# Delta-rule recurrence: KS product for both value heads in one matmul, with new PSUM placement for KS and the state update

A Trainium2 kernel in raw Bass, reviewed for correctness before it was run.

## The reference

~~~python
import numpy as np
import jax
import jax.numpy as jnp
def _softmax(x, axis=-1):
    return jax.nn.softmax(x, axis=axis)
def _gelu(x):
    return jax.nn.gelu(x, approximate=True)
def _silu(x):
    return jax.nn.silu(x)
def _sigmoid(x):
    return jax.nn.sigmoid(x)
def _layernorm(x, axis=-1, eps=1e-05):
    m = jnp.mean(x, axis=axis, keepdims=True)
    v = jnp.var(x, axis=axis, keepdims=True)
    return (x - m) / jnp.sqrt(v + eps)
def _scatter_add(tgt, idx, src, axis=0):
    return tgt.at[idx].add(src)
def _segment_sum(src, seg, n):
    return jax.ops.segment_sum(src, seg, n)
kernel_name = 'mk_recurrent_d2_jaxref_r8_5a699d'
def setup_inputs(seed: int=0):
    np.random.seed(seed)
    _w = jnp.asarray
    def _L0_attn_setup():
        import math
        import jax, jax.numpy as jnp
        import numpy as np
        B, T, D = (2, 256, 256)
        NH, NKV = (32, 8)
        HD = D // NH
        key = jax.random.key(seed)
        kx, kq, kk, kv, ko = jax.random.split(key, 5)
        s = 1.0 / math.sqrt(D)
        return {'x': jax.random.normal(kx, (B, T, D), dtype=jnp.float32), 'wq': jax.random.normal(kq, (D, NH * HD), dtype=jnp.float32) * s, 'wk': jax.random.normal(kk, (D, NKV * HD), dtype=jnp.float32) * s, 'wv': jax.random.normal(kv, (D, NKV * HD), dtype=jnp.float32) * s, 'wo': jax.random.normal(ko, (NH * HD, D), dtype=jnp.float32) * s}
    _L0_attn_in = _L0_attn_setup()
    def _L0_ffn_setup():
        import jax, jax.numpy as jnp
        import numpy as np
        NUM_EXPERTS = 32
        TOP_K = 4
        HIDDEN = 256
        INTER = 96
        key = jax.random.key(seed)
        k1, k2, k3, k4 = jax.random.split(key, 4)
        hidden_states = jax.random.normal(k1, (4, 64, HIDDEN), dtype=jnp.float32)
        gate = jax.random.normal(k2, (HIDDEN, NUM_EXPERTS), dtype=jnp.float32) * 0.02
        gate_up_proj = jax.random.normal(k3, (NUM_EXPERTS, HIDDEN, 2 * INTER), dtype=jnp.float32) * 0.02
        down_proj = jax.random.normal(k4, (NUM_EXPERTS, INTER, HIDDEN), dtype=jnp.float32) * 0.02
        return {'hidden_states': hidden_states, 'gate': gate, 'gate_up_proj': gate_up_proj, 'down_proj': down_proj}
    _L0_ffn_in = _L0_ffn_setup()
    def _L1_attn_setup():
        import jax, jax.numpy as jnp
        import numpy as np
        NV, NK, DK, DV, KC = (32, 16, 128, 128, 4)
        EPS = 1e-06
        def _silu(x):
            return x * jax.nn.sigmoid(x)
        def _l2norm(x):
            return x * jax.lax.rsqrt(jnp.sum(x * x, axis=-1, keepdims=True) + EPS)
        def _gated_delta_rule(q, k, v, g, beta):
            tm = lambda x: jnp.moveaxis(x, 1, 0)
            B, T, H = (q.shape[0], q.shape[1], q.shape[2])
            S0 = jnp.zeros((B, H, q.shape[-1], v.shape[-1]), q.dtype)
            def step(S, xs):
                qt, kt, vt, gt, bt = xs
                S = S * jnp.exp(gt)[..., None, None]
                kS = jnp.einsum('bhk,bhkv->bhv', kt, S)
                S = S + bt[..., None, None] * kt[..., :, None] * (vt - kS)[..., None, :]
                o = jnp.einsum('bhk,bhkv->bhv', qt, S)
                return (S, o)
            _, o = jax.lax.scan(step, S0, (tm(q), tm(k), tm(v), tm(g), tm(beta)))
            return jnp.moveaxis(o, 0, 1)
        key = jax.random.key(seed)
        ks = jax.random.split(key, 10)
        B, T, D = (2, 512, 256)
        key_dim, value_dim = (NK * DK, NV * DV)
        conv_dim = 2 * key_dim + value_dim
        s = 0.02
        return {'hidden_states': jax.random.normal(ks[0], (B, T, D), jnp.float32), 'W_qkv': jax.random.normal(ks[1], (D, conv_dim), jnp.float32) * s, 'W_z': jax.random.normal(ks[2], (D, value_dim), jnp.float32) * s, 'W_b': jax.random.normal(ks[3], (D, NV), jnp.float32) * s, 'W_a': jax.random.normal(ks[4], (D, NV), jnp.float32) * s, 'conv_w': jax.random.normal(ks[5], (conv_dim, KC), jnp.float32) * 0.2, 'dt_bias': jnp.ones((NV,), jnp.float32), 'A_log': jnp.log(jax.random.uniform(ks[6], (NV,), jnp.float32, 0.5, 16.0)), 'norm_w': jnp.ones((DV,), jnp.float32), 'W_out': jax.random.normal(ks[7], (value_dim, D), jnp.float32) * s}
    _L1_attn_in = _L1_attn_setup()
    def _L1_ffn_setup():
        import jax, jax.numpy as jnp
        import numpy as np
        H = 256
        I = 176
        E = 8
        K = 2
        B, S = (2, 256)
        key = jax.random.key(seed)
        k0, k1, k2, k3, k4 = jax.random.split(key, 5)
        scale = 1.0 / np.sqrt(H)
        x = jax.random.normal(k0, (B, S, H), dtype=jnp.float32)
        Wr = jax.random.normal(k1, (H, E), dtype=jnp.float32) * scale
        Wg = jax.random.normal(k2, (E, H, I), dtype=jnp.float32) * scale
        Wu = jax.random.normal(k3, (E, H, I), dtype=jnp.float32) * scale
        Wd = jax.random.normal(k4, (E, I, H), dtype=jnp.float32) * (1.0 / np.sqrt(I))
        return {'x': x, 'Wr': Wr, 'Wg': Wg, 'Wu': Wu, 'Wd': Wd}
    _L1_ffn_in = _L1_ffn_setup()
    _d = {'L0_attn_x': _L0_attn_in['x'], 'L0_attn_wq': _L0_attn_in['wq'], 'L0_attn_wk': _L0_attn_in['wk'], 'L0_attn_wv': _L0_attn_in['wv'], 'L0_attn_wo': _L0_attn_in['wo'], 'L0_ffn_gate': _L0_ffn_in['gate'], 'L0_ffn_gate_up_proj': _L0_ffn_in['gate_up_proj'], 'L0_ffn_down_proj': _L0_ffn_in['down_proj'], 'L1_attn_W_qkv': _L1_attn_in['W_qkv'], 'L1_attn_W_z': _L1_attn_in['W_z'], 'L1_attn_W_b': _L1_attn_in['W_b'], 'L1_attn_W_a': _L1_attn_in['W_a'], 'L1_attn_conv_w': _L1_attn_in['conv_w'], 'L1_attn_dt_bias': _L1_attn_in['dt_bias'], 'L1_attn_A_log': _L1_attn_in['A_log'], 'L1_attn_norm_w': _L1_attn_in['norm_w'], 'L1_attn_W_out': _L1_attn_in['W_out'], 'L1_ffn_Wr': _L1_ffn_in['Wr'], 'L1_ffn_Wg': _L1_ffn_in['Wg'], 'L1_ffn_Wu': _L1_ffn_in['Wu'], 'L1_ffn_Wd': _L1_ffn_in['Wd']}
    _x0 = _d['L0_attn_x']
    _d['L0_attn_x'] = jax.random.normal(jax.random.fold_in(jax.random.key(seed), 1), (1, 1024, 256), dtype=_x0.dtype)
    del _x0
    return _d
def reference(L0_attn_x, L0_attn_wq, L0_attn_wk, L0_attn_wv, L0_attn_wo, L0_ffn_gate, L0_ffn_gate_up_proj, L0_ffn_down_proj, L1_attn_W_qkv, L1_attn_W_z, L1_attn_W_b, L1_attn_W_a, L1_attn_conv_w, L1_attn_dt_bias, L1_attn_A_log, L1_attn_norm_w, L1_attn_W_out, L1_ffn_Wr, L1_ffn_Wg, L1_ffn_Wu, L1_ffn_Wd):
    def _L0_attn_ref(x, wq, wk, wv, wo):
        import math
        import jax, jax.numpy as jnp
        import numpy as np
        B, T, D = (2, 256, 256)
        NH, NKV = (32, 8)
        HD = D // NH
        bsz, seqlen, _ = x.shape
        q = (x @ wq).reshape(bsz, seqlen, NH, HD).transpose(0, 2, 1, 3)
        k = (x @ wk).reshape(bsz, seqlen, NKV, HD).transpose(0, 2, 1, 3)
        v = (x @ wv).reshape(bsz, seqlen, NKV, HD).transpose(0, 2, 1, 3)
        rep = NH // NKV
        k = jnp.repeat(k, rep, axis=1)
        v = jnp.repeat(v, rep, axis=1)
        att = jnp.einsum('bhqd,bhkd->bhqk', q.astype(jnp.float32), k.astype(jnp.float32)) / math.sqrt(HD)
        mask = jnp.triu(jnp.ones((seqlen, seqlen), dtype=bool), k=1)
        att = jnp.where(mask[None, None, :, :], -jnp.inf, att)
        att = jax.nn.softmax(att, axis=-1)
        y = jnp.einsum('bhqk,bhkd->bhqd', att, v.astype(jnp.float32)).astype(q.dtype)
        y = y.transpose(0, 2, 1, 3).reshape(bsz, seqlen, NH * HD)
        return y @ wo
    def _L0_ffn_ref(hidden_states, gate, gate_up_proj, down_proj):
        import jax, jax.numpy as jnp
        import numpy as np
        NUM_EXPERTS = 32
        TOP_K = 4
        HIDDEN = 256
        INTER = 96
        batch_size = hidden_states.shape[0]
        x = hidden_states.reshape(-1, HIDDEN)
        num_tokens = x.shape[0]
        router_logits = jnp.einsum('TD,DE->TE', x, gate)
        routing_weights = jax.nn.softmax(router_logits.astype(jnp.float32), axis=-1)
        top_k_weights, top_k_indices = jax.lax.top_k(routing_weights, TOP_K)
        top_k_weights = top_k_weights / top_k_weights.sum(axis=-1, keepdims=True)
        top_k_weights = top_k_weights.astype(x.dtype)
        router_weights = jnp.zeros((num_tokens, NUM_EXPERTS), dtype=x.dtype)
        token_indices = jnp.broadcast_to(jnp.arange(num_tokens)[:, None], top_k_indices.shape)
        router_weights = router_weights.at[token_indices, top_k_indices].set(top_k_weights)
        gate_up = jnp.einsum('TD,EDF->TEF', x, gate_up_proj)
        g, u = jnp.split(gate_up, 2, axis=-1)
        gated = u * jax.nn.silu(g)
        next_states = jnp.einsum('TEF,EFD->TED', gated, down_proj)
        next_states = (next_states * router_weights[..., None]).sum(axis=1)
        return next_states.reshape(batch_size, -1, HIDDEN)
    def _L1_attn_ref(hidden_states, W_qkv, W_z, W_b, W_a, conv_w, dt_bias, A_log, norm_w, W_out):
        import jax, jax.numpy as jnp
        import numpy as np
        NV, NK, DK, DV, KC = (32, 16, 128, 128, 4)
        EPS = 1e-06
        def _silu(x):
            return x * jax.nn.sigmoid(x)
        def _l2norm(x):
            return x * jax.lax.rsqrt(jnp.sum(x * x, axis=-1, keepdims=True) + EPS)
        def _gated_delta_rule(q, k, v, g, beta):
            tm = lambda x: jnp.moveaxis(x, 1, 0)
            B, T, H = (q.shape[0], q.shape[1], q.shape[2])
            S0 = jnp.zeros((B, H, q.shape[-1], v.shape[-1]), q.dtype)
            def step(S, xs):
                qt, kt, vt, gt, bt = xs
                S = S * jnp.exp(gt)[..., None, None]
                kS = jnp.einsum('bhk,bhkv->bhv', kt, S)
                S = S + bt[..., None, None] * kt[..., :, None] * (vt - kS)[..., None, :]
                o = jnp.einsum('bhk,bhkv->bhv', qt, S)
                return (S, o)
            _, o = jax.lax.scan(step, S0, (tm(q), tm(k), tm(v), tm(g), tm(beta)))
            return jnp.moveaxis(o, 0, 1)
        B, T, D = hidden_states.shape
        key_dim, value_dim = (NK * DK, NV * DV)
        mixed = hidden_states @ W_qkv
        z = (hidden_states @ W_z).reshape(B, T, NV, DV)
        beta = jax.nn.sigmoid(hidden_states @ W_b)
        a = hidden_states @ W_a
        g = -jnp.exp(A_log) * jax.nn.softplus(a + dt_bias)
        xp = jnp.pad(mixed, ((0, 0), (KC - 1, 0), (0, 0)))
        conv = sum((xp[:, i:i + T, :] * conv_w[:, i] for i in range(KC)))
        mixed = _silu(conv)
        q, k, v = jnp.split(mixed, [key_dim, 2 * key_dim], axis=-1)
        q = q.reshape(B, T, NK, DK)
        k = k.reshape(B, T, NK, DK)
        v = v.reshape(B, T, NV, DV)
        rep = NV // NK
        q = jnp.repeat(q, rep, axis=2)
        k = jnp.repeat(k, rep, axis=2)
        q = _l2norm(q) * DK ** (-0.5)
        k = _l2norm(k)
        o = _gated_delta_rule(q, k, v, g, beta)
        var = jnp.mean(o * o, axis=-1, keepdims=True)
        o = o * jax.lax.rsqrt(var + 1e-06) * norm_w * _silu(z)
        return o.reshape(B, T, value_dim) @ W_out
    def _L1_ffn_ref(x, Wr, Wg, Wu, Wd):
        import jax, jax.numpy as jnp
        import numpy as np
        H = 256
        I = 176
        E = 8
        K = 2
        B, S = (2, 256)
        router_logits = jnp.einsum('bsh,he->bse', x, Wr)
        probs = jax.nn.softmax(router_logits.astype(jnp.float32), axis=-1)
        topk_w, topk_idx = jax.lax.top_k(probs, K)
        topk_w = topk_w / jnp.sum(topk_w, axis=-1, keepdims=True)
        onehot = jax.nn.one_hot(topk_idx, E, dtype=topk_w.dtype)
        combine = jnp.einsum('bsk,bske->bse', topk_w, onehot)
        g = jnp.einsum('bsh,ehi->besi', x, Wg)
        u = jnp.einsum('bsh,ehi->besi', x, Wu)
        h = jax.nn.silu(g) * u
        y = jnp.einsum('besi,eih->besh', h, Wd)
        out = jnp.einsum('bse,besh->bsh', combine.astype(x.dtype), y)
        return out
    x = L0_attn_x
    xn = _layernorm(x, axis=-1)
    s = _L0_attn_ref(xn, L0_attn_wq, L0_attn_wk, L0_attn_wv, L0_attn_wo)
    g = _silu(_L0_ffn_ref(xn, L0_ffn_gate, L0_ffn_gate_up_proj, L0_ffn_down_proj))
    x = x + s * g
    xn = _layernorm(x, axis=-1)
    s = _L1_attn_ref(xn, L1_attn_W_qkv, L1_attn_W_z, L1_attn_W_b, L1_attn_W_a, L1_attn_conv_w, L1_attn_dt_bias, L1_attn_A_log, L1_attn_norm_w, L1_attn_W_out)
    g = _silu(_L1_ffn_ref(xn, L1_ffn_Wr, L1_ffn_Wg, L1_ffn_Wu, L1_ffn_Wd))
    x = x + s * g
    return x
_drawn_inputs = setup_inputs
def setup_inputs(seed=0):
    import zlib
    import numpy as np
    out = dict(_drawn_inputs(seed))
    spreads = {'L1_attn_dt_bias': (1.0, 0.6), 'L1_attn_norm_w': (1.0, 0.6)}
    factors = {'L0_attn_wq': 8.0,
     'L0_attn_wk': 8.0,
     'L0_attn_wv': 8.0,
     'L0_attn_wo': 8.0,
     'L0_ffn_gate': 8.0,
     'L0_ffn_gate_up_proj': 8.0,
     'L0_ffn_down_proj': 8.0,
     'L1_attn_W_qkv': 4.528,
     'L1_attn_W_z': 4.567,
     'L1_attn_W_b': 8.0,
     'L1_attn_W_a': 8.0,
     'L1_attn_conv_w': 4.551,
     'L1_attn_A_log': 8.0,
     'L1_attn_W_out': 4.544,
     'L1_ffn_Wr': 5.241,
     'L1_ffn_Wg': 4.948,
     'L1_ffn_Wu': 4.63,
     'L1_ffn_Wd': 4.614}
    for name, (base, spread) in spreads.items():
        noise = np.random.default_rng([zlib.crc32(name.encode()), seed]).standard_normal(out[name].shape)
        drawn = base * np.exp(spread * noise) if base else spread * noise
        out[name] = jnp.asarray(drawn.astype(out[name].dtype))
    for name, factor in factors.items():
        out[name] = (out[name] * factor).astype(out[name].dtype)
    return out
~~~

## The kernel before

This version passed the check below.

Parts that the change does not touch are left out, as marked.

~~~python
from contextlib import ExitStack
import numpy as np
import concourse.bass as bass
from concourse import mybir
ALU = mybir.AluOpType
ACT = mybir.ActivationFunctionType
AX = mybir.AxisListType
F32 = mybir.dt.float32
BF16 = mybir.dt.bfloat16
I32 = mybir.dt.int32
P = 128
T, D = 1024, 256
NC = T // P
KT = D // P
HALF = 512
NH, NKV, HD = 32, 8, 8
REP = NH // NKV
E0, TOP0, F0 = 32, 4, 96
G0 = 4
TILES0 = G0 * F0 // P
E1, TOP1, F1 = 8, 2, 176
TILES1 = E1 * F1 // P
ESEL = 32
NV, NK, DK = 32, 16, 128
TAPS = 4
LEVELS = 7
UNITS = 2 * NC
NEG = -1e30
PAIRS = [(0, 0), (0, 1), (1, 0), (1, 1), (0, 2), (2, 0)]
QROWS = HD * len(PAIRS)
SCALE = float(HD) ** -0.5
LN_EPS = 1e-5
class Memory:
    pass
class Chain:
# ... lines 36 to 42 left out
    def link(self, instruction):
        self(instruction)
        self.wait()
def dve_layer_norm(dve, step, x, st, mv, xn, s_var, s_rstd, rstd):
    for c in range(NC):
        step(dve.bn_stats(st[:, c, :], x[:, c, :]))
# ... lines 49 to 69 left out
def dve_route(dve, step, logits, n_exp, k, rev, w, b, s_logit, s_exp, w3b, w3f):
# ... lines 71 to 92 left out
    step.link(dve.tensor_tensor(acc[:, :, 0:n_exp], pick[:, :, 0:n_exp], pr[:, :, 0:n_exp], ALU.mult))
    step.link(dve.tensor_reduce(r1[:, :], acc[:, :, 0:n_exp], AX.X, ALU.add))
    step.link(dve.reciprocal(r1[:, :], r1[:, :]))
    step.link(dve.tensor_tensor(acc[:, :, 0:n_exp], acc[:, :, 0:n_exp], col(r1), ALU.mult))
# ... lines 97 to 102 left out
def build(nc, x, w_attn, w_o, gate0, gu0, down0, w_conv, w_tap, w_z, w_out, w_ba, dt_bias, a_log, norm_w,
          router1, gu1, down1, out):
    with ExitStack() as ctx:
        m = Memory()
        def sb(name, shape, dt=F32):
            return ctx.enter_context(nc.sbuf_tensor(name, shape, dt))
        m.ps = ctx.enter_context(nc.psum_tensor("ps", [P, 8, HALF], F32))
# ... lines 110 to 123 left out
        m.yacc = sb("yacc", [P, NC, D])
        m.st = sb("bn_st", [P, NC, 6])
        m.mv = sb("bn_mv", [P, NC, 2])
        m.rstd = sb("rstd", [P, NC])
        with ExitStack() as l0:
            def sb0(name, shape, dt=F32):
                return l0.enter_context(nc.sbuf_tensor(name, shape, dt))
# ... lines 131 to 146 left out
        with ExitStack() as l1:
            m.sel1 = l1.enter_context(nc.sbuf_tensor("sel1", [P, E1 * F1], BF16))
            m.wT3 = l1.enter_context(nc.sbuf_tensor("l1_wT3", [P, T], BF16))
# ... lines 150 to 153 left out
def stage_inputs(nc, m, x, w_attn, w_o, gate0):
    with ExitStack() as ctx:
        def sb(name, shape, dt=F32):
            return ctx.enter_context(nc.sbuf_tensor(name, shape, dt))
        def sem(name):
            return ctx.enter_context(nc.semaphore(name))
        ps = m.ps
        NQ, NKC = NH * HD, NKV * HD
# ... lines 162 to 170 left out
        scratch_q = nc.dram_tensor("scratch_q", [3, NQ, T], BF16).ap()
        scratch_k = nc.dram_tensor("scratch_k", [3, NKC, T], BF16).ap()
# ... lines 173 to 242 left out
        def _(dve):
            step = Chain(dve, s_dve)
            dve.wait_ge(in_x, 16)
            dve_layer_norm(dve, step, m.x, m.st, m.mv, m.xn, s_var, s_rstd, m.rstd)
            step.wait()
            dve.memset(m.qst[:], 0.0).then_inc(s_zero, 1)
# ... lines 249 to 312 left out
def stage_moe0_and_maxima(nc, m, gu0, down0):
    PASSES = E0 // G0
    FW = G0 * F0
    SBANKS = REP * 12
    NJ = 2 * TILES0
    with ExitStack() as ctx:
        def sb(name, shape, dt=F32):
            return ctx.enter_context(nc.sbuf_tensor(name, shape, dt))
        def sem(name):
            return ctx.enter_context(nc.semaphore(name))
# ... lines 323 to 332 left out
        scratch_m = nc.dram_tensor("scratch_m", [3, NH, T], BF16).ap()
# ... lines 334 to 359 left out
        def _(pe):
            pe.sem_inc(s_gu, 1)
            pe.sem_inc(s_dn, 1)
            with pe.Fori(0, PASSES) as i:
                n_bank = 0
                order = [(hh, b) for hh in range(REP) for b in score_banks(hh)]
                def score_bank():
# ... lines 367 to 371 left out
                    mm = pe.matmul(ps[:, bank, 0:cols], m.qst[:, bass.ds(i * REP + hh, 1), qt * P:(qt + 1) * P],
                                   m.kst[:, bass.ds(i, 1), half * HALF:half * HALF + cols],
                                   start=True, stop=not diag)
                    if diag:
                        mm = pe.matmul(ps[:, bank, cols - P:cols], m.future[:], m.identb[:], start=False, stop=True)
                    mm.then_inc(s_sc, 1)
                    n_bank += 1
                pe.wait_ge(s_wgu, i * 16 + 16)
                for j in range(NJ):
# ... lines 381 to 394 left out
                    pe.matmul(ps[:, 4, :], m.sel0[0:3 * ESEL, bass.ds(i * FW + tile * P, P)], m.wT3[0:3 * ESEL, cols],
                              start=True, stop=True).then_inc(s_w, 1)
                    score_bank()
                pe.wait_ge(s_wd, i * 16 + 16)
# ... lines 399 to 428 left out
        def _(dve):
# ... lines 430 to 436 left out
            with dve.Fori(0, PASSES) as i:
# ... lines 438 to 446 left out
                def hidden(j):
# ... lines 448 to 450 left out
                    dve.scalar_tensor_tensor(out=gs[:, j % 2, :], in0=th[:, j % 2, :], scalar=1.0, in1=ps[:, 2 * (j % 2), :],
                                             op0=ALU.add, op1=ALU.mult).then_inc(s_gs, 1)
                    if j < NJ - 1:
                        maximum()
# ... lines 455 to 476 left out
                for c2 in range(NC // 2):
# ... lines 478 to 481 left out
                    dve.tensor_tensor(m.yacc[:, 2 * c2:2 * c2 + 2, :], m.yacc[:, 2 * c2:2 * c2 + 2, :],
                                      ps[:, 5 - c2 % 2, :].rearrange("p (c d) -> p c d", c=2), ALU.add).then_inc(s_y, 1)
                    maximum()
                assert n_bank == SBANKS
# ... lines 486 to 494 left out
def stage_attention(nc, m):
    with ExitStack() as ctx:
        def sb(name, shape, dt=F32):
            return ctx.enter_context(nc.sbuf_tensor(name, shape, dt))
        def sem(name):
            return ctx.enter_context(nc.semaphore(name))
# ... lines 501 to 512 left out
        UN = NC * REP
        @block.tensor
        def _(pe):
            pe.sem_inc(s_pv, 2)
            with pe.Fori(0, NKV) as i:
# ... lines 518 to 531 left out
                for kt in range(NC):
                    cols = T - kt * P
                    for h in range(REP):
# ... lines 535 to 538 left out
                        while done < cols:
                            w = min(HALF, cols - done)
                            mm = pe.matmul(ps[:, b0 + done // HALF, 0:w], m.kst[:, bass.ds(i, 1), kt * P:(kt + 1) * P],
                                           m.qst[:, bass.ds(i * REP + h, 1), kt * P + done:kt * P + done + w],
                                           start=True, stop=done > 0)
                            if done == 0:
                                mm = pe.matmul(ps[:, b0, 0:P], m.identb[:], m.future[:], start=False, stop=True)
                            done += w
                        mm.then_inc(s_sc, 1)
# ... lines 548 to 588 left out
        def _(dve):
# ... lines 590 to 603 left out
            dve.wait_ge(s_inv, 1)
            step.link(dve.scalar_tensor_tensor(out=m.yacc[:], in0=tanh_y, scalar=1.0, in1=m.yacc[:], op0=ALU.add, op1=ALU.mult))
            dve.wait_ge(s_s, 1)
            src = ps[:, 0:4, :].rearrange("p b (c d) -> p (b c) d", d=D)
            step.link(dve.scalar_tensor_tensor(out=m.yacc[:], in0=m.yacc[:], scalar=0.5, in1=src, op0=ALU.mult, op1=ALU.mult))
            step.link(dve.tensor_tensor(m.x[:], m.x[:], m.yacc[:], ALU.add))
def stage_store(nc, m, out):
    with ExitStack() as ctx:
        s_out = ctx.enter_context(nc.semaphore("out_stored"))
# ... lines 613 to 617 left out
def stage_l1_inputs(nc, m, router1, w_ba, dt_bias, a_log, norm_w, w_tap):
    with ExitStack() as ctx:
        def sb(name, shape, dt=F32):
            return ctx.enter_context(nc.sbuf_tensor("l1_" + name, shape, dt))
        def sem(name):
            return ctx.enter_context(nc.semaphore(name))
# ... lines 624 to 658 left out
        def _(pe):
# ... lines 660 to 674 left out
            gall = m.g[:, 0:NV, :].rearrange("p h c -> p (h c)")
            pe.matmul(ps[:, 6, 0:NV * NC], m.upto[:], gall, start=True, stop=True)
            pe.matmul(ps[:, 6, NV * NC:], m.after[:], gall, start=True, stop=True)
            pe.matmul(ps[:, 7, 0:NV * NC], m.ones[:], gall, start=True, stop=True).then_inc(s_gc, 1)
            pe.wait_ge(s_w3, 1)
            for c in range(NC):
# ... lines 681 to 699 left out
        def _(dve):
            step = Chain(dve, s_dve)
            dve_layer_norm(dve, step, m.x, m.st, m.mv, m.xn, s_var, s_rstd, m.rstd)
            dve.wait_ge(in_w, 96)
            step.link(dve.tensor_scalar(m.norm_w[:], nw[:], 0.5, None, ALU.mult))
# ... lines 705 to 710 left out
            step.link(dve.tensor_copy(beta, ba[:, 0:NV, :]))
            step.link(dve.tensor_tensor(za[:], ba[:, NV:, :], dtb[:].unsqueeze(2).broadcast_to(full), ALU.add))
            step.link(dve.scalar_tensor_tensor(out=sa[:], in0=za[:], scalar=-1.0, in1=za[:], op0=ALU.mult, op1=ALU.min))
            dve.sem_inc(s_ab, 1)
            dve.wait_ge(s_eab, 3)
            step.link(dve.tensor_scalar(beta, beta, 1.0, None, ALU.add))
            step.link(dve.reciprocal(beta, beta))
            step.link(dve.tensor_copy(m.beta[:, NV:, :], m.beta[:, 0:2, :]))
            step.link(dve.tensor_scalar(sa[:], ea[:], 2.0, None, ALU.add))
            step.link(dve.reciprocal(sa[:], sa[:]))
            step.link(dve.tensor_tensor(sa[:], sa[:], ea[:], ALU.mult))
            step.link(dve.tensor_tensor(s2[:], sa[:], sa[:], ALU.mult))
            step.link(dve.tensor_scalar(pol[:], s2[:], 1.0 / 15, 1.0 / 13, ALU.mult, ALU.add))
            for n in (11, 9, 7, 5, 3, 1):
                step.link(dve.tensor_tensor(pol[:], pol[:], s2[:], ALU.mult))
                step.link(dve.tensor_scalar(pol[:], pol[:], 1.0 / n, None, ALU.add))
            step.link(dve.scalar_tensor_tensor(out=pol[:], in0=pol[:], scalar=2.0, in1=sa[:], op0=ALU.mult, op1=ALU.mult))
            step.link(dve.scalar_tensor_tensor(out=pol[:], in0=za[:], scalar=0.0, in1=pol[:], op0=ALU.max, op1=ALU.add))
            step.link(dve.tensor_tensor(pol[:], pol[:], alg[:].unsqueeze(2).broadcast_to(full), ALU.mult))
            step.link(dve.tensor_scalar(g, pol[:], -1.0, -110.0, ALU.mult, ALU.max))
# ... lines 731 to 738 left out
def stage_moe1(nc, m, gu1, down1):
    with ExitStack() as ctx:
        def sb(name, shape, dt=F32):
            return ctx.enter_context(nc.sbuf_tensor("l1_" + name, shape, dt))
        def sem(name):
            return ctx.enter_context(nc.semaphore(name))
# ... lines 745 to 763 left out
        def _(pe):
            pe.sem_inc(s_gu, 1)
            pe.sem_inc(s_dn, 1)
            with pe.Fori(0, TILES1) as i:
                pe.wait_ge(s_wgu, i * 16 + 16)
                for half in range(2):
# ... lines 770 to 777 left out
                    pe.matmul(ps[:, 4 + 3 * half, :], m.sel1[0:3 * ESEL, bass.ds(i * P, P)], m.wT3[0:3 * ESEL, cols],
                              start=True, stop=True).then_inc(s_w, 1)
                pe.wait_ge(s_wd, i * 16 + 16)
                for c2 in range(NC // 2):
# ... lines 782 to 784 left out
                    for c in (2 * c2, 2 * c2 + 1):
                        mm = pe.matmul(ps[:, 5 + c2 % 2, (c % 2) * D:(c % 2 + 1) * D], hid[:, c * P:(c + 1) * P], wd[:],
                                       start=True, stop=True)
                    mm.then_inc(s_dn, 1)
        @block.scalar
# ... lines 790 to 796 left out
        def _(dve):
# ... lines 798 to 803 left out
            with dve.Fori(0, TILES1) as i:
                for half in range(2):
                    cols = slice(half * HALF, (half + 1) * HALF)
                    dve.wait_ge(s_th, i * 2 + half + 1)
                    dve.scalar_tensor_tensor(out=gs[:, half, :], in0=th[:, half, :], scalar=1.0, in1=ps[:, 2 * half, :],
                                             op0=ALU.add, op1=ALU.mult).then_inc(s_gs, 1)
                    dve.wait_ge(s_gs, i * 2 + half + 3)
                    dve.wait_ge(s_dn, i * 4 + 1)
# ... lines 812 to 816 left out
                for c2 in range(NC // 2):
                    dve.wait_ge(s_dn, i * 4 + c2 + 2)
                    dve.tensor_tensor(m.yacc[:, 2 * c2:2 * c2 + 2, :], m.yacc[:, 2 * c2:2 * c2 + 2, :],
                                      ps[:, 5 + c2 % 2, :].rearrange("p (c d) -> p c d", c=2), ALU.add).then_inc(s_y, 1)
BLK = 16
NB = P // BLK
FIRST = 4
DOUBLINGS = [(lv, e) for lv in range(FIRST, LEVELS) for e in range(2)]
ND = len(DOUBLINGS)
SUBS = 2 * BLK - 1
SUB_BANKS = [(0, (0, 1)), (1, (2, 3)), (2, (4, 5, 6)), (3, (7, 8, 9, 10, 11)), (4, (12, 13, 14))]
def stage_delta(nc, m, w_conv, w_z, w_out):
    with ExitStack() as ctx:
        def sb(name, shape, dt=F32):
            return ctx.enter_context(nc.sbuf_tensor(name, shape, dt))
        def sem(name):
            return ctx.enter_context(nc.semaphore(name))
# ... lines 834 to 840 left out
        thc = sb("tanh_conv", [P, T])
        kq = sb("kq", [P, NC, 2, P])
        sq = sb("squares", [P, 2, T])
        ss = sb("sumsq", [P, 2, NC])
# ... lines 845 to 847 left out
        NAMES = {n: i for i, n in enumerate(("a1", "a1_after", "egc_rq", "neg_egc", "etot"))}
        scal = sb("unit_scalars", [P, len(NAMES), 2, NC])
        knat = sb("k_nat", [P, NC, P])
        vnat = sb("v_nat", [P, 2, NC, P])
        gm_q = sb("gmask_Q", [P, 2, NC, P])
        e_p = sb("decay_P", [P, 2, NC, P])
# ... lines 854 to 864 left out
        xs = sb("X", [P, 2, NC, P // 2])
        st = sb("S", [P, 2, P])
        wsb = sb("W", [P, 2, 2, P])
        qs = sb("QS", [P, 2, 2, P])
        tz = sb("tanh_z", [P, 2 * P])
# ... lines 870 to 875 left out
        oT = m.xn[:].rearrange("p c d -> p (c d)").rearrange("p (e t) -> p e t", e=2)
        y = sb("y_delta", [P, NC, D])
        s_wc, s_wz, s_wo = sem("w_conv_in"), sem("w_z_in"), sem("w_out_in")
        s_pj, s_raw, s_conv, s_tc, s_cvd = (sem("projected"), sem("raw_copied"), sem("convolved"), sem("conv_tanh"),
                                            sem("conv_done"))
        s_taps, s_dconv, s_rn, s_irk = sem("taps_staged"), sem("tap_added"), sem("rsqrts_made"), sem("norms_made")
        s_sq, s_ss, s_sse, s_sc = sem("squared"), sem("sumsq_made"), sem("sumsq_eps"), sem("scalars_made")
        s_gm, s_kq, s_d, s_e, s_kk, s_u = (sem("gmask_made"), sem("kq_copied"), sem("D_made"), sem("E_made"), sem("kk_made"),
                                           sem("U_made"))
        s_u32, s_um, s_uc, s_rk, s_ch = sem("U32_copied"), sem("U32_masked"), sem("U16_made"), sem("rows_spread"), sem("chain")
        s_p0, s_p1 = sem("P_spread_0"), sem("P_spread_1")
        s_kt, s_kn, s_vn, s_qt, s_q = (sem("kv_transposed"), sem("k_nat_made"), sem("v_nat_made"), sem("P_transposed"),
                                       sem("Q_begun"))
        s_x, s_xt, s_y, s_yt, s_t, s_pt = (sem("X_made"), sem("X_taken"), sem("QX_made"), sem("QX_taken"), sem("Q_transposed"),
                                           sem("P_made"))
        s_ot, s_ote, s_op, s_ya = sem("o_transposed"), sem("oT_made"), sem("out_made"), sem("y_added")
        s_ks, s_qsm, s_r, s_w, s_wa, s_ws = (sem("KS_made"), sem("QS_made"), sem("R_made"), sem("W_made"), sem("Wa_made"),
                                             sem("Ws_made"))
        s_su, s_S, s_aw, s_qe, s_o = sem("S_update"), sem("S_made"), sem("AW_made"), sem("QS_scaled"), sem("O_made")
        s_zp, s_tz, s_zs, s_oz, s_var, s_rr, s_og = (sem("z_made"), sem("z_tanh"), sem("z_silu"), sem("oz_made"),
                                                     sem("o_var_made"), sem("o_rsqrt_made"), sem("og_made"))
        s_dve, s_pool, s_init, s_passed = sem("dve_steps"), sem("pool_steps"), sem("constants_made"), sem("pool_wait_passed")
        block = ctx.enter_context(nc.Block())
        def sc(name, e, c):
            return scal[:, NAMES[name], e, c:c + 1]
        def chunks(ap):
            return ap.rearrange("p c i -> p (c i)")
        KS_BANK, W_BANK = (0, 2), (1, 7)
        def two_banks(b):
            return ps[:, b:b + 2, :].rearrange("p b n -> p (b n)")
        def sub_columns(k):
            for bank, ks in SUB_BANKS:
                at = 0
                for q in ks:
                    if q == k:
                        return bank, at
                    at += UNITS * (BLK - 1 - q)
        @block.sync
        def _(sp):
            sp.dma_start(wc[:].rearrange("p k n -> p (k n)"), w_conv[0]).then_inc(s_wc, 16)
            sp.dma_start(wo[:].rearrange("p e n -> p (e n)"), w_out[0]).then_inc(s_wo, 16)
            with sp.Fori(0, NK) as i:
                sp.wait_ge(s_pj, i * 8 + 8)
                sp.dma_start(wc[:].rearrange("p k n -> p (k n)"), w_conv[bass.ds(i + 1, 1)].rearrange("i p n -> (i p) n")).then_inc(s_wc, 16)
                sp.wait_ge(s_zp, i * NC + 1)
                sp.dma_start(wz[:].rearrange("p k n -> p (k n)"), w_z[bass.ds(i, 1)].rearrange("i p n -> (i p) n")).then_inc(s_wz, 16)
                sp.wait_ge(s_op, i * 4 + 4)
                sp.dma_start(wo[:].rearrange("p e n -> p (e n)"), w_out[bass.ds(i, 1)].rearrange("i p n -> (i p) n")).then_inc(s_wo, 16)
        @block.tensor
        def _(pe):
            pe.sem_inc(s_zp, 1)
            def project(r, n):
                if n == 0:
                    pe.wait_ge(s_wc, r * 16 + 16)
                if n > 1:
# ... lines 931 to 935 left out
            def sum_squares(r):
                pe.wait_ge(s_sq, r * 2 + 2)
                pe.wait_ge(s_raw, r * 8 + 7)
                for n in range(2):
                    for c in range(NC):
                        mm = pe.matmul(ps[:, 6, n * NC + c:n * NC + c + 1], sq[:, n, c * P:(c + 1) * P], m.ones[:, 0:1],
                                       start=True, stop=True)
                mm.then_inc(s_ss, 1)
            def turn_outputs(i, n):
# ... lines 945 to 973 left out
            with pe.Fori(0, NK) as i:
                pe.wait_ge(s_gm, i + 1)
                for b in range(4):
                    if b == 3:
                        pe.wait_ge(s_o, i * NC + 1)
                    pe.matmul(ps[:, b, :], m.after[:], chunks(gm_q[:, b // 2, 4 * (b % 2):4 * (b % 2) + 4, :]),
                              start=True, stop=False)
                    mm = pe.matmul(ps[:, b, :], m.identb[:], m.future[:].unsqueeze(1).broadcast_to([P, 4, P]),
                                   start=False, stop=True)
                    mm.then_inc(s_d, 1)
                pe.wait_ge(s_kq, i + 1)
# ... lines 985 to 987 left out
                for b in range(4):
                    for c in (2 * b, 2 * b + 1):
                        mm = pe.matmul(ps[:, 4 + b, (c % 2) * 256:(c % 2 + 1) * 256], kq[:, c, 0, :],
                                       kq[:, c, :, :].rearrange("p a i -> p (a i)"), start=True, stop=True)
                    mm.then_inc(s_kk, 1)
                pe.wait_ge(s_e, i * 4 + 4)
# ... lines 994 to 1018 left out
                for bank, ks in SUB_BANKS:
                    for k in ks:
                        at, n = sub_columns(k)[1], BLK - 1 - k
                        mm = pe.matmul(ps[:, bank, at:at + UNITS * n], row[:, k, :], uc[:, :, k + 1:], start=True, stop=True)
                    mm.then_inc(s_rk, 1)
                for n in range(4):
# ... lines 1025 to 1031 left out
                for lv in range(FIRST, LEVELS):
                    s = 1 << lv
                    n0 = 2 * (lv - FIRST)
                    for e in range(2):
                        if lv > FIRST:
                            pe.wait_ge(s_yt, i * ND + n0 + e - 1)
                        for c in range(NC):
                            dst = ps[:, e, c * 64:(c + 1) * 64].rearrange("p (b s) -> p b s", s=s)
                            mm = pe.matmul(dst, u[:, e, c, :], gm_q[:, e, c, :].rearrange("p (b t s) -> p b t s", t=2, s=s)[:, :, 0, :],
                                           start=True, stop=True)
                        mm.then_inc(s_x, 1)
                    for e in range(2):
                        pe.wait_ge(s_xt, i * ND + n0 + e + 1)
                        if lv > FIRST:
                            pe.wait_ge(s_pt, i * ND + n0 + e - 1)
                        for c in range(NC):
                            mm = pe.matmul(ps[:, e, c * 64:(c + 1) * 64], e_p[:, e, c, :], xs[:, e, c, :], start=True, stop=True)
                        mm.then_inc(s_y, 1)
                    if lv < LEVELS - 1:
                        project(i + 1, 2 * (lv - FIRST) + 4)
                    else:
                        sum_squares(i + 1)
                    for e in range(2):
                        pe.wait_ge(s_yt, i * ND + n0 + e + 1)
                        for c in range(NC):
                            mm = pe.transpose(ps[:, 2 + 2 * e + c // 4, (c % 4) * P:(c % 4 + 1) * P], gm_q[:, e, c, :], m.ident[:])
                        mm.then_inc(s_t, 1)
                    if lv < LEVELS - 1:
                        project(i + 1, 2 * (lv - FIRST) + 5)
                pe.wait_ge(s_pt, i * ND + ND)
                for c in range(NC):
                    if c:
                        for e in range(2):
                            pe.wait_ge(s_S, i * 14 + 2 * c + e - 1)
                            pe.matmul(ps[:, KS_BANK[e], 0:P], kq[:, c, 0, :], st[:, e, :], start=True, stop=True).then_inc(s_ks, 1)
                        if c > 1:
                            pe.wait_ge(s_qe, i * 7 + c - 1)
                        pe.matmul(ps[:, 4, 0:256], kq[:, c, 1, :], st[:].rearrange("p e n -> p (e n)"),
                                  start=True, stop=True).then_inc(s_qsm, 1)
                    if c >= 4:
                        project_z(i, c, 5)
                    if c:
                        pe.wait_ge(s_wa, i * NC + c)
                    else:
                        pe.wait_ge(s_raw, i * 8 + 16)
                    for e in range(2):
                        if c:
                            pe.wait_ge(s_r, i * 14 + 2 * c + e - 1)
                        pe.matmul(ps[:, W_BANK[e], 0:P], e_p[:, e, c, :], vnat[:, e, c, :], start=True, stop=True).then_inc(s_w, 1)
                    if c < NC - 1:
                        for e in range(2):
                            pe.wait_ge(s_ws, i * 14 + 2 * c + e + 1)
                            pe.matmul(ps[:, KS_BANK[e], 0:P], knat[:, c, :], wsb[:, 1, e, :], start=True, stop=True).then_inc(s_su, 1)
                    if c:
                        pe.wait_ge(s_o, i * NC + c + 1)
                    pe.wait_ge(s_wa, i * NC + c + 1)
                    for e in range(2):
                        mm = pe.matmul(ps[:, 3, e * P:(e + 1) * P], att[:, e, c, :], wsb[:, 0, e, :], start=True, stop=True)
                    mm.then_inc(s_aw, 1)
            pe.wait_ge(s_o, NK * NC + 1)
            for n in range(4):
                turn_outputs(NK, n)
            for n in range(4):
                project_out(NK, n)
        @block.scalar
        def _(act):
            def copy_raw(r, n):
                act.wait_ge(s_pj, r * 8 + n + 1)
                if isinstance(r, int):
                    if n == 0:
                        act.wait_ge(s_init, 1)
                else:
                    act.wait_ge(s_conv, r * 4 + (n // 2) - 3)
                at = TAPS - 1 + (n % 2) * HALF
                nc.scalar.copy(raw[:, n // 2, at:at + HALF], ps[:, 6 + n % 2, :]).then_inc(s_raw, 1)
            def tanh_conv(r, t):
                act.wait_ge(s_conv, r * 4 + t + 1)
                if not (isinstance(r, int) and t == 0):
                    act.wait_ge(s_cvd, r * 4 + t)
                nc.scalar.activation(thc[:], cv[:, t, :], ACT.Tanh).then_inc(s_tc, 1)
# ... lines 1112 to 1115 left out
            def copy_kq(r):
                act.wait_ge(s_cvd, r * 4 + 2)
                for n in range(2):
                    op = nc.scalar.copy(kq[:, :, n, :], cv[:, 1 - n, :].rearrange("p (c i) -> p c i", i=P))
                op.then_inc(s_kq, 1)
            def variance(i, c):
# ... lines 1122 to 1141 left out
            with act.Fori(0, NK) as i:
# ... lines 1143 to 1146 left out
                act.wait_ge(s_kt, i * 3 + 1)
                nc.scalar.copy(chunks(knat[:]), two_banks(4)).then_inc(s_kn, 1)
                tanh_z(i, 1)
                act.wait_ge(s_u, i * 4 + 4)
# ... lines 1151 to 1177 left out
                for c in range(NC):
# ... lines 1179 to 1185 left out
                    for e in range(2):
                        act.wait_ge(s_w, i * 16 + 2 * c + e + 1)
                        if c < NC - 1:
                            act.wait_ge(s_ws, i * 14 + 2 * c + e + 1)
                        op = nc.scalar.activation(wsb[:, 0, e, :], ps[:, W_BANK[e], 0:P], ACT.Copy, scale=sc("a1", e, c))
                    op.then_inc(s_wa, 1)
                    if c >= 4:
# ... lines 1193 to 1204 left out
        def _(pool):
# ... lines 1206 to 1258 left out
            with pool.Fori(0, NK) as i:
# ... lines 1260 to 1277 left out
                passed()
                g.tensor_scalar(ro[:], var[:], 1.0 / DK, 1e-6, ALU.mult, ALU.add).then_inc(s_rr, 1)
                pool.wait_ge(s_rr, i * 2 + 3)
                g.tensor_tensor(ro[:], ro[:], m.minus_half[:, 0:1].unsqueeze(2).broadcast_to([P, NC, 2]), ALU.pow).then_inc(s_rr, 1)
# ... lines 1282 to 1285 left out
        def _(dve):
            step = Chain(dve, s_dve)
            def conv_op(r, t, k):
# ... lines 1289 to 1294 left out
                elif k < TAPS:
                    op = dve.scalar_tensor_tensor(out=cv[:, t, :], in0=raw[:, t, at:at + T], scalar=tap[:, t, at:at + 1],
                                                  in1=cv[:, t, :], op0=ALU.mult, op1=ALU.add)
                if k < TAPS - 1:
                    op.then_inc(s_dconv, 1)
# ... lines 1300 to 1302 left out
                else:
                    dve.wait_ge(s_tc, r * 4 + t + 1)
                    dve.scalar_tensor_tensor(out=cv[:, t, :], in0=thc[:], scalar=1.0, in1=cv[:, t, :],
                                             op0=ALU.add, op1=ALU.mult).then_inc(s_cvd, 1)
            def add_eps(r):
                dve.wait_ge(s_ss, r + 1)
                dve.tensor_scalar(ss[:].rearrange("p n c -> p (n c)"), ps[:, 6, 0:2 * NC], 1e-6, None, ALU.add).then_inc(s_sse, 1)
            def add_out(i, n):
                dve.wait_ge(s_op, i * 4 + n + 1)
                dve.tensor_tensor(y[:, 2 * n:2 * n + 2, :], y[:, 2 * n:2 * n + 2, :],
                                  ps[:, n % 2, :].rearrange("p (c d) -> p c d", c=2), ALU.add).then_inc(s_ya, 1)
            def silu_z(i, c):
                dve.wait_ge(s_tz, i * NC + c + 1)
                dve.wait_ge(s_oz, i * NC + c + 1)
                dve.scalar_tensor_tensor(out=zs[:, c, :], in0=tz[:], scalar=1.0, in1=ps[:, 2 + c % 2 if c < 4 else 5, 0:256],
                                         op0=ALU.add, op1=ALU.mult).then_inc(s_zs, 1)
            step.link(dve.memset(y[:], 0.0))
            dve.sem_inc(s_o, 1)
# ... lines 1321 to 1328 left out
            dve.wait_ge(s_init, 7)
            step.link(dve.tensor_reduce(eye1[:], eye[:].rearrange("p b i -> p i b"), AX.X, ALU.add))
            step.link(dve.tensor_reduce(hmask[:], bmask[:].rearrange("p (q t) -> p t q", t=2), AX.X, ALU.add))
            for t in range(4):
                for k in range(TAPS + 1):
# ... lines 1334 to 1336 left out
            with dve.Fori(0, NK) as i:
# ... lines 1338 to 1356 left out
                dve.wait_ge(s_um, i + 1)
                dve.tensor_tensor(uc[:], u32[:, :, 0, :], u32[:, :, 1, :], ALU.add).then_inc(s_uc, 1)
                dve.wait_ge(s_irk, i + 1)
                for e in range(2):
                    dve.wait_ge(s_kt, i * 3 + e + 2)
                    dve.tensor_tensor(vnat[:, e], ps[:, (6, 4)[e]:(6, 4)[e] + 2, :].rearrange("p b (c n) -> p (b c) n", n=P),
                                      irk[:].unsqueeze(2).broadcast_to([P, NC, P]), ALU.mult).then_inc(s_vn, 1)
                for n in range(4):
# ... lines 1365 to 1395 left out
                    for e in range(2):
                        dve.wait_ge(s_x, i * ND + n0 + e + 1)
                        mask = m.lmask[:, lv, :].unsqueeze(1).broadcast_to([P, NC, 64])
                        dve.tensor_tensor(xs[:, e], ps[:, e, :].rearrange("p (c n) -> p c n", c=NC), mask, ALU.mult).then_inc(s_xt, 1)
                        if e == 0:
                            more(1)
                    for e in range(2):
                        dve.wait_ge(s_y, i * ND + n0 + e + 1)
                        dst = gm_q[:, e, :, :].rearrange("p c (b t s) -> p c b t s", t=2, s=s)[:, :, :, 0, :]
                        dve.tensor_tensor(dst, dst, ps[:, e, :].rearrange("p (c b s) -> p c b s", c=NC, s=s), ALU.subtract).then_inc(s_yt, 1)
                    more(3)
                def outputs(c):
                    dve.wait_ge(s_aw, i * NC + c + 1)
                    if c == 0:
                        op = dve.tensor_scalar(o[:, c, :, :], ps[:, 3, 0:256].rearrange("p (e n) -> p e n", e=2),
                                               rs[:, 0, c:c + 1], None, ALU.mult)
                    else:
                        dve.wait_ge(s_qe, i * 7 + c)
                        for e in range(2):
                            op = dve.scalar_tensor_tensor(out=o[:, c, e, :], in0=ps[:, 3, e * P:(e + 1) * P],
                                                          scalar=rs[:, 0, c:c + 1], in1=qs[:, c % 2, e, :],
                                                          op0=ALU.mult, op1=ALU.add)
                    op.then_inc(s_o, 1)
                more(1)
                for c in range(NC):
                    if c:
                        for e in range(2):
                            dve.wait_ge(s_ks, i * 14 + 2 * c + e - 1)
                            dve.scalar_tensor_tensor(out=vnat[:, e, c, :], in0=ps[:, KS_BANK[e], 0:P],
                                                     scalar=sc("neg_egc", e, c), in1=vnat[:, e, c, :],
                                                     op0=ALU.mult, op1=ALU.add).then_inc(s_r, 1)
                    if c < NC - 1:
                        for e in range(2):
                            dve.wait_ge(s_w, i * 16 + 2 * c + e + 1)
                            dve.tensor_scalar(wsb[:, 1, e, :], ps[:, W_BANK[e], 0:P], sc("a1_after", e, c), None,
                                              ALU.mult).then_inc(s_ws, 1)
                    if c:
                        outputs(c - 1)
                    if c < NC - 1:
                        for e in range(2):
                            dve.wait_ge(s_su, i * 14 + 2 * c + e + 1)
                            if c == 0:
                                op = dve.tensor_copy(st[:, e, :], ps[:, KS_BANK[e], 0:P])
                            else:
                                op = dve.scalar_tensor_tensor(out=st[:, e, :], in0=st[:, e, :], scalar=sc("etot", e, c),
                                                              in1=ps[:, KS_BANK[e], 0:P], op0=ALU.mult, op1=ALU.add)
                            op.then_inc(s_S, 1)
                    if c == 1:
                        add_eps(i + 1)
                    if c in (0, 1, 3):
                        more(1)
                    if c >= 4:
                        silu_z(i, c)
                outputs(NC - 1)
                assert not todo
            dve.wait_ge(s_rr, NK * 2 + 2)
            dve.wait_ge(s_oz, NK * NC + NC)
            dve.tensor_tensor(og[:], og[:], ro[:].unsqueeze(3).broadcast_to([P, NC, 2, P]), ALU.mult).then_inc(s_og, 1)
            for n in range(4):
                add_out(NK, n)
            dve.wait_ge(s_tz, NK * NC + 1)
            dve.wait_ge(s_ya, NK * 4 + 5)
            step.link(dve.scalar_tensor_tensor(out=m.yacc[:], in0=zs[:], scalar=1.0, in1=m.yacc[:], op0=ALU.add, op1=ALU.mult))
            step.link(dve.scalar_tensor_tensor(out=m.yacc[:], in0=m.yacc[:], scalar=0.5, in1=y[:], op0=ALU.mult, op1=ALU.mult))
            step.link(dve.tensor_tensor(m.x[:], m.x[:], m.yacc[:], ALU.add))
def kernel(**inputs):
    import numpy as _np
    import concourse.bacc as _bacc
    from concourse import mybir as _mybir
    from concourse.bass_utils import run_bass_kernel_spmd as _run
    a = {k: _np.asarray(v) for k, v in inputs.items()}
    packed = {
        "x": a["L0_attn_x"],
# ... lines 1469 to 1488 left out
    for name, v in packed.items():
        v = _np.ascontiguousarray(v)
        arrays[f"in_{name}"] = v
        args.append(nc.dram_tensor(f"in_{name}", v.shape, _mybir.dt.from_np(v.dtype), kind="ExternalInput").ap())
    args.append(nc.dram_tensor("out_0", (1, 1024, 256), _mybir.dt.float32, kind="ExternalOutput").ap())
# ... lines 1494 to 1502 left out
~~~

## The change

In the chunk loop of `stage_delta`, the two per-head matmuls that form K·S share the same stationary `kq[:, c, 0, :]`. They become one 256-column matmul over both heads' state, as QS already is. KS for both heads now lives in bank 0 and the state update for both heads in bank 2, each head taking a 128-column half. The semaphore `s_ks` then counts one increment per chunk instead of two, which saves a weight load and a wait per chunk.

~~~diff
--- before.py
+++ after.py
@@ -899,9 +899,9 @@
         def sc(name, e, c):
             return scal[:, NAMES[name], e, c:c + 1]
         def chunks(ap):
             return ap.rearrange("p c i -> p (c i)")
-        KS_BANK, W_BANK = (0, 2), (1, 7)
+        W_BANK = (1, 7)
         def two_banks(b):
             return ps[:, b:b + 2, :].rearrange("p b n -> p (b n)")
         def sub_columns(k):
             for bank, ks in SUB_BANKS:
@@ -1060,11 +1060,11 @@
                         project(i + 1, 2 * (lv - FIRST) + 5)
                 pe.wait_ge(s_pt, i * ND + ND)
                 for c in range(NC):
                     if c:
-                        for e in range(2):
-                            pe.wait_ge(s_S, i * 14 + 2 * c + e - 1)
-                            pe.matmul(ps[:, KS_BANK[e], 0:P], kq[:, c, 0, :], st[:, e, :], start=True, stop=True).then_inc(s_ks, 1)
+                        pe.wait_ge(s_S, i * 14 + 2 * c)
+                        pe.matmul(ps[:, 0, 0:2 * P], kq[:, c, 0, :], st[:].rearrange("p e n -> p (e n)"),
+                                  start=True, stop=True).then_inc(s_ks, 1)
                         if c > 1:
                             pe.wait_ge(s_qe, i * 7 + c - 1)
                         pe.matmul(ps[:, 4, 0:256], kq[:, c, 1, :], st[:].rearrange("p e n -> p (e n)"),
                                   start=True, stop=True).then_inc(s_qsm, 1)
@@ -1080,9 +1080,9 @@
                         pe.matmul(ps[:, W_BANK[e], 0:P], e_p[:, e, c, :], vnat[:, e, c, :], start=True, stop=True).then_inc(s_w, 1)
                     if c < NC - 1:
                         for e in range(2):
                             pe.wait_ge(s_ws, i * 14 + 2 * c + e + 1)
-                            pe.matmul(ps[:, KS_BANK[e], 0:P], knat[:, c, :], wsb[:, 1, e, :], start=True, stop=True).then_inc(s_su, 1)
+                            pe.matmul(ps[:, 2, e * P:(e + 1) * P], knat[:, c, :], wsb[:, 1, e, :], start=True, stop=True).then_inc(s_su, 1)
                     if c:
                         pe.wait_ge(s_o, i * NC + c + 1)
                     pe.wait_ge(s_wa, i * NC + c + 1)
                     for e in range(2):
@@ -1419,10 +1419,10 @@
                 more(1)
                 for c in range(NC):
                     if c:
                         for e in range(2):
-                            dve.wait_ge(s_ks, i * 14 + 2 * c + e - 1)
-                            dve.scalar_tensor_tensor(out=vnat[:, e, c, :], in0=ps[:, KS_BANK[e], 0:P],
+                            dve.wait_ge(s_ks, i * 7 + c)
+                            dve.scalar_tensor_tensor(out=vnat[:, e, c, :], in0=ps[:, 0, e * P:(e + 1) * P],
                                                      scalar=sc("neg_egc", e, c), in1=vnat[:, e, c, :],
                                                      op0=ALU.mult, op1=ALU.add).then_inc(s_r, 1)
                     if c < NC - 1:
                         for e in range(2):
@@ -1434,12 +1434,12 @@
                     if c < NC - 1:
                         for e in range(2):
                             dve.wait_ge(s_su, i * 14 + 2 * c + e + 1)
                             if c == 0:
-                                op = dve.tensor_copy(st[:, e, :], ps[:, KS_BANK[e], 0:P])
+                                op = dve.tensor_copy(st[:, e, :], ps[:, 2, e * P:(e + 1) * P])
                             else:
                                 op = dve.scalar_tensor_tensor(out=st[:, e, :], in0=st[:, e, :], scalar=sc("etot", e, c),
-                                                              in1=ps[:, KS_BANK[e], 0:P], op0=ALU.mult, op1=ALU.add)
+                                                              in1=ps[:, 2, e * P:(e + 1) * P], op0=ALU.mult, op1=ALU.add)
                             op.then_inc(s_S, 1)
                     if c == 1:
                         add_eps(i + 1)
                     if c in (0, 1, 3):
~~~

## The check

The check is the build for the chip, then a run in the instruction-level simulator with its race detector on. The run must end, and the outputs must be finite and agree with the reference within bounds. The ways it can end:

A. it passes
B. a data race: two accesses to the same memory (SBUF, PSUM or DRAM) that nothing orders, a PSUM bank conflict among them
C. a semaphore race: a wait that different increments can meet, or an increment or clear that is not ordered with a wait and can change what the wait sees
D. deadlock or hang: instructions wait on each other for ever, whether the build finds the cycle, the simulator stops, or the run times out
E. NaN or inf turns up in an output or on the way
F. wrong values: finite, but they differ from the reference by more than the check allows
G. a read of memory that was never written or still holds another tile's data, or an access out of bounds
H. the build refuses the kernel: no space, an operand or instruction that the hardware rules do not allow, or a check of the builder such as low-precision accumulation
I. the chip stops the program with an error

## The review, before the run

**Counts.**
- `s_ks` now rises once for each c = 1..7, so 7 per trip. DVE waits `i * 7 + c`, which is met exactly by the KS matmul of chunk c. Both heads use the same wait, and the single matmul completes both halves.
- `s_S` rises 14 times per trip. `pe.wait_ge(s_S, i * 14 + 2 * c)` needs both updates of chunk c-1: 14i + 2(c-1) + 2. This is correct for a moving operand that covers both heads.
- `s_su`, `s_ws`, `s_r` and `s_w` keep their counts. No circular wait appears: KS(c) needs S(c-1), which needs su(c-1), all earlier in both programs.

**Shapes and values.** `st[:].rearrange("p e n -> p (e n)")` is 256 fp32 columns, inside one bank, and QS already uses the same view. Output half `e * P:(e + 1) * P` matches head e. Each matmul is a closed group (`start=True, stop=True`). The written-bits that su(e=1) clears in bank 2 therefore hurt no open sum, and head 0's data stays.

**Bank 0.** PE writes KS(c), and DVE reads both halves after `s_ks`. The next KS write comes after PE has waited on `s_r` for both heads and on `s_S`. The next trip's D matmul into bank 0 also follows the `s_r` waits of c = 7. Earlier use of bank 0 in the level loop is closed by the `s_yt` and `s_pt` waits. Safe.

**`st`.** DVE rewrites it only after `s_su` of the same chunk. PE raises that after KS and QS in program order. Safe.

**Bank 2 between chunks.** su(c) is issued after PE waited for `s_S` at 14i + 2c, so both reads of chunk c-1 are over. The last read (c = 6) is covered by the wait at c = 7. Safe.

**Bank 2 within a chunk.** This deserves the least trust. PE runs, for e = 0 then 1:
`pe.wait_ge(s_ws, i * 14 + 2 * c + e + 1)`, then a matmul into `ps[:, 2, e * P:(e + 1) * P]`, then an increment of `s_su`.
DVE still waits per head: `dve.wait_ge(s_su, i * 14 + 2 * c + e + 1)`, then reads `ps[:, 2, e * P:(e + 1) * P]`.

Take i = 0, c = 0:
1. DVE writes `wsb[:, 1, 0, :]`, so `s_ws` = 1. PE writes bank 2, columns 0:128, so `s_su` = 1.
2. DVE writes `wsb[:, 1, 1, :]`, so `s_ws` = 2. PE may now write bank 2, columns 128:256.
3. DVE has no `outputs` call at c = 0. It goes straight to `s_su >= 1`, already met or about to be, and runs `dve.tensor_copy(st[:, 0, :], ps[:, 2, 0:P])`.

Steps 2 and 3 both begin once `s_ws` reaches 2. PE's e = 1 write does not wait for `s_S`, and DVE's e = 0 read does not wait for `s_su` = 2. Nothing orders the write against the read.

The bytes differ, but the bank and all four partition quadrants are the same. The Trainium skill's PSUM page states that two engines on one bank and quadrant collide even at disjoint columns, and that guarding must be by bank. Before the change, head 0 was in bank 0 and head 1 in bank 2, so this per-head wait was enough.

For c >= 1, `outputs(c - 1)` sits between the two on DVE. That makes overlap less likely in time but adds no ordering.

The surrounding code respects this rule. ACT waits on `s_ws` before reading a `W_BANK` that DVE also only reads, and that wait has no other visible purpose. W keeps its heads in banks 1 and 7. AW puts both heads in bank 3 but signals once, after the second matmul. Bank 2 needs the same treatment: a wait for `i * 14 + 2 * c + 2` before either read, or two banks.

**Numerics.** Each output column has the same products as before, so no difference is expected.

Chances: A 9%, B 85%, C 1%, D 1%, E 0.5%, F 1.5%, G 0.5%, H 1%, I 0.5%.

Forecast: B

## The result

The version failed with a data race.

~~~text
PsumBankConflict: PSUM bank conflict (core 0): DVE READ(ps) and the earlier PE WRITE(ps) both use PSUM bank 2, partitions 0-31, and nothing orders them: the earlier instruction is PE instruction #2848 and engine DVE is only synchronized with PE instructions through #2847. Two engines may not access one 2048-byte PSUM bank within the same 32-partition quadrant at the same time, reads included and whether or not their bytes overlap (here partitions 0-127 on PE and 0-127 on DVE): the bank is one single-ported RAM per partition and the hardware does not arbitrate. On trn2 the NEFF runs to completion and NRT reports TRAINIUM_NC_ERROR_TYPE_PSUM_COLLISION (NRT_EXEC_COMPLETED_WITH_ERR, code 1004), a colliding read can return corrupted data and a colliding Activation or DVE write is mostly dropped; measured for every pairing of a PE write, an Activation read or write and a DVE read or write in one block, clean across quadrants and across banks. Order the two with a semaphore wait, or put them on different banks. (neuron-cc's scheduler fences such pairs, in a pass concourse does not run; Tile serializes the accesses to each PSUM bank.)
Prior Instruction I-3564 :  PE Matmult wait:S[Ws_made]>=R[PE_tmp_3561] out=[dt.float32@ps_set+1152:[[4096, 128], [1, 128]]] in=[dt.float32@W_set+384:[[512, 128], [1, 128]], dt.float32@k_nat_set:[[1024, 128], [1, 128]]] start_tensor_calc=True stop_tensor_calc=True tile_size=(128, 128) tile_position=(0, 0)  update:S[S_update]++1
Current Instruction I-4862 : DVE TensorCopy wait:S[S_update]>=R[DVE_tmp_4859] out=[dt.float32@S_set:[[256, 128], [1, 128]]] in=[dt.float32@ps_set+1024:[[4096, 128], [1, 128]]]  update:S[S_made]++1
~~~

## The repair

A later version passed the same check. Against the failing version:

~~~diff
--- before.py
+++ after.py
@@ -894,19 +894,19 @@
         s_su, s_S, s_aw, s_qe, s_o = sem("S_update"), sem("S_made"), sem("AW_made"), sem("QS_scaled"), sem("O_made")
         s_zp, s_tz, s_zs, s_oz, s_var, s_rr, s_og = (sem("z_made"), sem("z_tanh"), sem("z_silu"), sem("oz_made"),
                                                      sem("o_var_made"), sem("o_rsqrt_made"), sem("og_made"))
         s_dve, s_pool, s_init, s_passed = sem("dve_steps"), sem("pool_steps"), sem("constants_made"), sem("pool_wait_passed")
         block = ctx.enter_context(nc.Block())
         def sc(name, e, c):
             return scal[:, NAMES[name], e, c:c + 1]
         def chunks(ap):
             return ap.rearrange("p c i -> p (c i)")
-        W_BANK = (1, 7)
+        SU_BANK, W_BANK = (2, 0), (1, 7)
         def two_banks(b):
             return ps[:, b:b + 2, :].rearrange("p b n -> p (b n)")
         def sub_columns(k):
             for bank, ks in SUB_BANKS:
                 at = 0
                 for q in ks:
                     if q == k:
                         return bank, at
                     at += UNITS * (BLK - 1 - q)
@@ -1075,19 +1075,19 @@
                     else:
                         pe.wait_ge(s_raw, i * 8 + 16)
                     for e in range(2):
                         if c:
                             pe.wait_ge(s_r, i * 14 + 2 * c + e - 1)
                         pe.matmul(ps[:, W_BANK[e], 0:P], e_p[:, e, c, :], vnat[:, e, c, :], start=True, stop=True).then_inc(s_w, 1)
                     if c < NC - 1:
                         for e in range(2):
                             pe.wait_ge(s_ws, i * 14 + 2 * c + e + 1)
-                            pe.matmul(ps[:, 2, e * P:(e + 1) * P], knat[:, c, :], wsb[:, 1, e, :], start=True, stop=True).then_inc(s_su, 1)
+                            pe.matmul(ps[:, SU_BANK[e], 0:P], knat[:, c, :], wsb[:, 1, e, :], start=True, stop=True).then_inc(s_su, 1)
                     if c:
                         pe.wait_ge(s_o, i * NC + c + 1)
                     pe.wait_ge(s_wa, i * NC + c + 1)
                     for e in range(2):
                         mm = pe.matmul(ps[:, 3, e * P:(e + 1) * P], att[:, e, c, :], wsb[:, 0, e, :], start=True, stop=True)
                     mm.then_inc(s_aw, 1)
             pe.wait_ge(s_o, NK * NC + 1)
             for n in range(4):
                 turn_outputs(NK, n)
@@ -1429,22 +1429,22 @@
                             dve.wait_ge(s_w, i * 16 + 2 * c + e + 1)
                             dve.tensor_scalar(wsb[:, 1, e, :], ps[:, W_BANK[e], 0:P], sc("a1_after", e, c), None,
                                               ALU.mult).then_inc(s_ws, 1)
                     if c:
                         outputs(c - 1)
                     if c < NC - 1:
                         for e in range(2):
                             dve.wait_ge(s_su, i * 14 + 2 * c + e + 1)
                             if c == 0:
-                                op = dve.tensor_copy(st[:, e, :], ps[:, 2, e * P:(e + 1) * P])
+                                op = dve.tensor_copy(st[:, e, :], ps[:, SU_BANK[e], 0:P])
                             else:
                                 op = dve.scalar_tensor_tensor(out=st[:, e, :], in0=st[:, e, :], scalar=sc("etot", e, c),
-                                                              in1=ps[:, 2, e * P:(e + 1) * P], op0=ALU.mult, op1=ALU.add)
+                                                              in1=ps[:, SU_BANK[e], 0:P], op0=ALU.mult, op1=ALU.add)
                             op.then_inc(s_S, 1)
                     if c == 1:
                         add_eps(i + 1)
                     if c in (0, 1, 3):
                         more(1)
                     if c >= 4:
                         silu_z(i, c)
                 outputs(NC - 1)
                 assert not todo
~~~

## Which parts matter

Each of these was run through the same check:

- only the part of the repair at lines 903 to 903 (from `W_BANK = (1, 7)`) of the failing version: failed with a data race, as before
- the repair without its part at lines 1084 to 1084 (from `pe.matmul(ps[:, 2, e * P:(e + 1) * P], knat[:, c, :], wsb[:, 1, e, :],`) of the failing version: failed with a data race, as before
- the repair without its part at lines 1438 to 1441 (from `op = dve.tensor_copy(st[:, e, :], ps[:, 2, e * P:(e + 1) * P])`) of the failing version: passed the check

## Why

**The fault.** On the PE, the changed code writes the state update of both heads into one bank:
`pe.matmul(ps[:, 2, e * P:(e + 1) * P], knat[:, c, :], wsb[:, 1, e, :], start=True, stop=True).then_inc(s_su, 1)`.
The DVE still consumes it head by head. It runs `dve.wait_ge(s_su, i * 14 + 2 * c + e + 1)` and then reads `ps[:, 2, e * P:(e + 1) * P]`. Before the change, `KS_BANK = (0, 2)` put head 0 in bank 0 and head 1 in bank 2, so a wait per head was enough.

**The instructions in the message.**
- The PE output is `ps_set+1152`. Since 1152 = 2·512 + 128, this is bank 2, column 128, so e = 1.
- Its moving operand `W_set+384` is 256 + 128, which is `wsb[:, 1, 1, :]`. `k_nat_set` at offset 0 is chunk c = 0.
- The DVE instruction is a TensorCopy from `ps_set+1024`, bank 2 column 0, into `S_set` at offset 0. That is the c = 0 branch for e = 0.

The outer trip i is not shown.

**Order of events at c = 0.**
1. The DVE's first `tensor_scalar` brings `s_ws` to 14i + 1. The PE runs the e = 0 matmul, and `s_su` becomes 14i + 1.
2. The DVE's second `tensor_scalar` brings `s_ws` to 14i + 2. The PE may run the e = 1 matmul, which waits for nothing else.
3. The DVE has no `outputs` call at c = 0. Its next wait is `s_su` ≥ 14i + 1, which the e = 0 matmul meets. It then reads bank 2.

Nothing orders the e = 1 write against that read. The message says the DVE is synchronized with PE instructions only through #2847 while the write is #2848. This fits #2847 being the e = 0 matmul, though the number is not decoded in the output. The bytes are disjoint, but the bank and all four quadrants are the same.

For c = 1..6, `outputs(c - 1)` stands in between on the DVE. Its `s_aw` wait is met by PE work placed before the chunk-c update, so it adds no order. The message reports only c = 0.

**What the repair does.** `SU_BANK` is `(2, 0)`, and the PE writes `ps[:, SU_BANK[e], 0:P]`. While the DVE reads head 0 in bank 2, the PE writes head 1 in bank 0. Bank 0 is free then. For c ≥ 1 both KS reads are behind the PE's `s_r` waits, and the next KS write waits for `s_S` at 14i + 2c, after both state reads. This removes the shared bank, so it is a cure and not a silencing of the check.

**Which part decides.** The definition alone fails as before, because nothing uses it. The repair without the PE line also fails as before, because both writes stay in bank 2. The PE line, with the definition it needs, removes the race. The DVE lines play no part in that: the repair without them passed.

That variant is still not a sound kernel. Its head 1 reads bank 2, columns 128:256, while the PE wrote that head to bank 0. As to values, its pass shows only that the output comparison did not notice this on these inputs. Why it did not is not settled by the evidence. The DVE lines are needed for the layout to agree.

The merged KS matmul is not the fault. One matmul fills both halves of bank 0 before its single `s_ks` increment, and the repair keeps it.

Keeping both heads in bank 2 and having the DVE wait for `i * 14 + 2 * c + 2` before either read would also order the pair. That is not run.

## On a chip

Yes. The tool message and the Trainium skill's page "PSUM — Partial Sum Buffer" both say that trn2 does not arbitrate such an overlap: the run ends with status 1004, and a colliding read can return wrong data, here the copy of head 0's state. Whether the two accesses overlap in a given run depends on timing, and no chip run is shown.

## The review in hindsight

The review was right, in the letter, the bank, the chunk and the pair of instructions. The deciding step was to count both semaphores at c = 0 and to see that "PE's e = 1 write does not wait for `s_S`, and DVE's e = 0 read does not wait for `s_su` = 2". It then applied the rule by bank and quadrant instead of stopping at "The bytes differ".

It also separated this from the two safe cases nearby. KS in bank 0 has both halves written by one matmul, and AW in bank 3 signals only after its second matmul. Of the two remedies it named, two banks is what the later version uses, and the wait for `i * 14 + 2 * c + 2` is not run. No real flaw is visible in the steps that can be checked against the code shown.

## What to carry to other kernels

When results that lay in two PSUM banks are moved into columns of one bank, recheck every wait per result: the reader of the first half must now also be ordered against the write of the second half. Count what each wait proves, and compare banks and quadrants, not byte ranges. One matmul that fills both halves before its only increment leaves no second write of that result to race the first read; with two matmuls and an increment each, check whether the reader waits for the last or the halves sit in different banks. Check too that the next write into each bank is ordered after these reads. A pass of the output comparison does not prove that reader and writer agree on a layout: the variant here that read the wrong bank for one head passed.
